# A change to a kernel

A Trainium2 kernel in Tile for eight cores. Each change is traced through the code before it is run; then its result is given, and at the end why.

## The inputs

From the reference program:

~~~python
kernel_name = 'mk_xattn_seq_d1_seqx_r2_5494d4'
~~~

The reference program's inputs, by name, type and shape, before any split over the cores:

~~~text
x: bfloat16 [8, 512, 512]
ctx_1024: bfloat16 [8, 120, 512]
L0_xattn_Wq: bfloat16 [512, 512]
L0_xattn_Wkv: bfloat16 [1024, 512]
L0_xattn_Wo: bfloat16 [512, 512]
L0_xattn_bo: bfloat16 [512]
L0_xattn_ln_q_g: bfloat16 [512]
L0_xattn_ln_q_b: bfloat16 [512]
L0_xattn_ln_kv_g: bfloat16 [512]
L0_xattn_ln_kv_b: bfloat16 [512]
L0_xattn_W1: bfloat16 [2048, 512]
L0_xattn_b1: bfloat16 [2048]
L0_xattn_W2: bfloat16 [512, 2048]
L0_xattn_b2: bfloat16 [512]
~~~

## The kernel

This version passes the check below.

~~~python
from concourse import mybir, bass
from concourse.libnrt import PhysicalAddress, get_dma_mask_from_physical, logical_to_physical_core_id
BF = mybir.dt.bfloat16
F32 = mybir.dt.float32
ALU = mybir.AluOpType
ACTF = mybir.ActivationFunctionType
AXX = mybir.AxisListType.X
AX = ("core_a", "core_b", "hbm")
D, H, HD, FF, NQ, NK = 512, 16, 32, 2048, 512, 120
EPS = 1e-5
SCALE = HD ** -0.5
def input_shard_spec():
    return {
        "x": (AX, None, None),
        "ctx_1024": (AX, None, None),
        "L0_xattn_Wkv": (AX, None),
        "L0_xattn_Wo": (AX, None),
        "L0_xattn_W1": (AX, None),
        "L0_xattn_W2": (None, AX),
    }
def kernel(tc, ins, outs):
    nc = tc.nc
    out = outs[0]
    W = {k[len("L0_xattn_"):]: v for k, v in ins.items() if k.startswith("L0_xattn_")}
    x_in, c_in = ins["x"], ins["ctx_1024"]
    groups = [list(range(8))]
    ET = mybir.EngineType
    with tc.sbuf_pool(name="sb", bufs=1) as p, tc.psum_pool(name="pS", bufs=3) as pS, \
            tc.psum_pool(name="pT", bufs=2) as pTp, tc.psum_pool(name="pG", bufs=3) as pG:
        def bank(pool, tag, dt=F32):
            return pool.tile([128, 512] if dt == F32 else [128, 1024], dt, name=tag, tag=tag)
        psS = lambda dt=F32: bank(pS, "psS", dt)
        psT = lambda dt=F32: bank(pTp, "psT", dt)
        psG = lambda dt=F32: bank(pG, "psG", dt)
        wq = p.tile([128, 4, 512], BF, name="wq")
        wkv = p.tile([128, 512], BF, name="wkv")
        wo = p.tile([64, 512], BF, name="wo")
        w1 = p.tile([128, 2, 512], BF, name="w1")
        w2 = p.tile([128, 4, 256], BF, name="w2")
        xs = p.tile([128, 4, 512], BF, name="xs")
        cs = p.tile([NK, 512], BF, name="cs")
        pr = [p.tile([8, 128], BF, name=f"pr{i}") for i in range(2)]
        pb = p.tile([16, 128], BF, name="pb")
        bo_b = p.tile([128, 512], BF, name="bo_b")
        b2_b = p.tile([128, 512], BF, name="b2_b")
        ident = p.tile([128, 128], BF, name="ident")
        mhalf = p.tile([128, 5], F32, name="mhalf")
        wkvt = p.tile([128, 4, 128], BF, name="wkvt")
        wot = p.tile([128, 4, 64], BF, name="wot")
        w1t = p.tile([128, 4, 256], BF, name="w1t")
        w2t = p.tile([128, 2, 512], BF, name="w2t")
        WQ = p.tile([128, 4, 4, 128], BF, name="WQ")
        WKV = p.tile([128, 8, 4, 128], BF, name="WKV")
        WO = p.tile([128, 8, 4, 64], BF, name="WO")
        W1 = p.tile([128, 8, 4, 256], BF, name="W1")
        W2 = p.tile([128, 8, 2, 512], BF, name="W2")
        gath = p.tile([128, 4, 8, 512], BF, name="gath")
        st = p.tile([128, 5, 6], F32, name="st")
        mv = p.tile([128, 5, 2], F32, name="mv")
        rs = p.tile([128, 5], F32, name="rs")
        xh = p.tile([128, 4, 512], BF, name="xh")
        ch = p.tile([NK, 512], BF, name="ch")
        prc = p.tile([128, 16], F32, name="prc")
        b1c = p.tile([128, 16], F32, name="b1c")
        xT = p.tile([128, 4, 512], BF, name="xT")
        cT = p.tile([128, 4, NK], BF, name="cT")
        qT = p.tile([128, 4, 512], BF, name="qT")
        kT = p.tile([128, 4, NK], BF, name="kT")
        v = p.tile([NK, 16, 33], BF, name="v")
        xb = p.tile([128, 4, 512], BF, name="xb")
        nmx = p.tile([128, 2, 2, 4, 4], BF, name="nmx")
        pT = p.tile([NK, 2, 16, 256], BF, name="pT")
        o = p.tile([128, 4, 512], BF, name="o")
        oT = p.tile([128, 4, 512], BF, name="oT")
        rden = p.tile([128, 4, 2, 8], F32, name="rden")
        x1 = p.tile([128, 4, 512], BF, name="x1")
        x1b = p.tile([128, 4, 512], BF, name="x1b")
        x1T = p.tile([128, 4, 512], BF, name="x1T")
        hT = p.tile([128, 16, 512], BF, name="hT")
        y = p.tile([128, 4, 512], BF, name="y")
        with tc.collective(replica_groups=groups, sems=10,
                           shared_outs=[t[:] for t in (WKV, WO, W1, W2, gath)]) as cc, \
                tc.manual_schedule(engines={ET.PE, ET.Activation, ET.DVE, ET.Pool}):
            wqv = W["Wq"][:, :].rearrange("(t p) c -> p t c", p=128)
            def par(eng, i, nm):
                eng.dma_start(out=pr[i // 2][4 * (i % 2):4 * (i % 2) + 4, :], in_=W[nm][:].rearrange("(a b) -> a b", b=128))
            nc.scalar.preload_act_table(ACTF.Exp)
            par(nc.gpsimd, 0, "ln_q_g")
            par(nc.gpsimd, 1, "ln_q_b")
            for t in range(2):
                nc.sync.dma_start(out=xs[:, t], in_=x_in[0, t * 128:(t + 1) * 128, :])
            nc.sync.dma_start(out=wkv[:], in_=W["Wkv"][:, :])
            nc.sync.dma_start(out=wq[:, 0:2], in_=wqv[:, 0:2])
            nc.sync.dma_start(out=cs[:], in_=c_in[0])
            nc.sync.dma_start(out=wq[:, 2:4], in_=wqv[:, 2:4])
            par(nc.sync, 2, "ln_kv_g")
            par(nc.sync, 3, "ln_kv_b")
            for t in range(2, 4):
                nc.sync.dma_start(out=xs[:, t], in_=x_in[0, t * 128:(t + 1) * 128, :])
            nc.gpsimd.memset(ident[:], 0.0)
            nc.gpsimd.affine_select(out=ident[:], in_=ident[:], compare_op=ALU.not_equal, fill=1.0, base=0,
                                    pattern=[[-1, 128]], channel_multiplier=1)
            nc.gpsimd.memset(mhalf[:], -0.5)
            nc.gpsimd.memset(v[:, :, 32:33], 1.0)
            def bcast(i, dst, src):
                inc = cc.remote_dma_broadcast_einops(
                    dst[:].rearrange("p r a b -> p r (a b)"), src[:].rearrange("p a b -> p (a b)"),
                    remote_sem=cc.sems[i], repeat="R p f -> S p R f")
                return lambda: cc.wait_inc(cc.sems[i], inc, acquire=[dst[:]])
            def stats(i, src, n):
                nc.vector.bn_stats(st[:n, i], src)
                nc.vector.bn_aggr(mv[:n, i], st[:n, i])
            def rstd(lo, hi, n):
                nc.gpsimd.tensor_scalar(rs[:n, lo:hi], mv[:n, lo:hi, 1], EPS, None, ALU.add)
                nc.gpsimd.tensor_tensor(rs[:n, lo:hi], rs[:n, lo:hi], mhalf[:n, lo:hi], ALU.pow)
            def norm(i, dst, src, n):
                nc.vector.tensor_scalar(dst, src, mv[:n, i, 0:1], rs[:n, i:i + 1], ALU.subtract, ALU.mult)
            def affine(eng, dst, src, g, b):
                if eng == "a":
                    nc.scalar.activation(dst, src, ACTF.Identity, bias=prc[:, b:b + 1], scale=prc[:, g:g + 1])
                else:
                    nc.vector.tensor_scalar(dst, src, prc[:, g:g + 1], prc[:, b:b + 1], ALU.mult, ALU.add)
            ps = psG(BF)
            for k in range(4):
                nc.tensor.transpose(ps[:, k * 128:(k + 1) * 128], wkv[:, k * 128:(k + 1) * 128], ident[:])
            nc.scalar.copy(wkvt[:].rearrange("p a b -> p (a b)"), ps[:, :512])
            def par_columns(i):
                ps = psT(BF)
                nc.tensor.transpose(ps[:, :8], pr[i][:], ident[:8, :8])
                nc.scalar.copy(prc[:, 8 * i:8 * i + 8], ps[:, :8])
            stats(0, xs[:, 0], 128)
            rstd(0, 1, 128)
            stats(1, xs[:, 1], 128)
            rstd(1, 2, 128)
            norm(0, xh[:, 0], xs[:, 0], 128)
            norm(1, xh[:, 1], xs[:, 1], 128)
            wait_kv = bcast(0, WKV, wkvt)
            stats(4, cs[:], NK)
            nc.gpsimd.dma_start(out=wo[:], in_=W["Wo"][:, :])
            nc.gpsimd.dma_start(out=w1[:], in_=W["W1"][:, :].rearrange("(t p) c -> p t c", p=128))
            rstd(4, 5, NK)
            nc.gpsimd.dma_start(out=w2[:], in_=W["W2"][:, :].rearrange("(t p) c -> p t c", p=128))
            nc.gpsimd.dma_start(out=pb[:], in_=W["b1"][:].rearrange("(a b) -> a b", b=128))
            def x_transposes(hf, pool, between):
                tl = [pool(BF) for _ in range(2)]
                for t in range(2):
                    if t:
                        between()
                    for k in range(4):
                        c0 = (k % 2) * 256 + t * 128
                        nc.tensor.transpose(tl[k // 2][:, c0:c0 + 128], xh[:, 2 * hf + t, k * 128:(k + 1) * 128], ident[:])
                return tl
            def x_evacuate(hf, tl, engs):
                for k in (0, 2, 1, 3):
                    affine(engs[k // 2], xT[:, k, hf * 256:(hf + 1) * 256], tl[k // 2][:, (k % 2) * 256:(k % 2 + 1) * 256],
                           k, 4 + k)
            def wq_transposes(m2, pool):
                ps = pool(BF)
                for mm in range(2):
                    for k in range(4):
                        nc.tensor.transpose(ps[:, (mm * 4 + k) * 128:(mm * 4 + k + 1) * 128],
                                            wq[:, 2 * m2 + mm, k * 128:(k + 1) * 128], ident[:])
                return WQ[:, 2 * m2:2 * m2 + 2], ps[:].rearrange("p (m k o) -> p m k o", m=2, k=4)
            dst, src = wq_transposes(0, psS)
            nc.scalar.copy(dst, src)
            tx = x_transposes(0, psS, lambda: par_columns(0))
            dst, src = wq_transposes(1, psG)
            x_evacuate(0, tx, "av")
            par_columns(1)
            norm(4, ch[:], cs[:], NK)
            nc.vector.tensor_copy(dst, src)
            def queries(hf, m2, eng, between=None):
                ps = psG()
                qs = slice(hf * 256, (hf + 1) * 256)
                for mm in range(2):
                    for k in (2, 3, 0, 1):
                        nc.tensor.matmul(ps[:, mm * 256:(mm + 1) * 256], lhsT=WQ[:, 2 * m2 + mm, k], rhs=xT[:, k, qs],
                                         start=k == 2, stop=k == 1)
                    if between and mm == 0:
                        between()
                dst, src = qT[:, 2 * m2:2 * m2 + 2, qs], ps[:].rearrange("p (m q) -> p m q", m=2)
                if eng == "a":
                    nc.scalar.mul(dst, src, SCALE)
                else:
                    nc.vector.tensor_scalar(dst, src, SCALE, None, ALU.mult)
            def keys(m2):
                ps = psT()
                for mm in range(2):
                    for k in range(4):
                        nc.tensor.matmul(ps[:, mm * 128:mm * 128 + NK], lhsT=WKV[:, 2 * m2 + mm, k], rhs=cT[:, k],
                                         start=k == 0, stop=k == 3)
                nc.scalar.copy(kT[:, 2 * m2:2 * m2 + 2], ps[:, :256].rearrange("p (m n) -> p m n", m=2)[:, :, :NK])
            def vals():
                ps = psG()
                for k in range(4):
                    nc.tensor.matmul(ps[:NK, :], lhsT=cT[:, k], rhs=WKV[:, 4:8, k], start=k == 0, stop=k == 3)
                nc.scalar.copy(v[:, :, :32], ps[:NK, :].rearrange("p (h d) -> p h d", h=16))
            def shard_wo():
                ps = psG(BF)
                for k in range(4):
                    nc.tensor.transpose(ps[:, k * 64:(k + 1) * 64], wo[:, k * 128:(k + 1) * 128], ident[:64, :64])
                nc.scalar.copy(wot[:].rearrange("p a b -> p (a b)"), ps[:, :256])
                return bcast(1, WO, wot)
            def shard_w1():
                ps = psG(BF)
                for k in range(4):
                    for t in range(2):
                        nc.tensor.transpose(ps[:, k * 256 + t * 128:k * 256 + (t + 1) * 128],
                                            w1[:, t, k * 128:(k + 1) * 128], ident[:])
                nc.scalar.copy(w1t[:].rearrange("p a b -> p (a b)"), ps[:])
                return bcast(2, W1, w1t)
            def shard_w2():
                ps = psG(BF)
                for f in range(2):
                    for t in range(4):
                        nc.tensor.transpose(ps[:, f * 512 + t * 128:f * 512 + (t + 1) * 128],
                                            w2[:, t, f * 128:(f + 1) * 128], ident[:])
                nc.vector.tensor_copy(w2t[:].rearrange("p a b -> p (a b)"), ps[:])
                return bcast(3, W2, w2t)
            def context():
                tl = [psT(BF), psG(BF)]
                for k in range(4):
                    nc.tensor.transpose(tl[k // 2][:, (k % 2) * 128:(k % 2) * 128 + NK], ch[:, k * 128:(k + 1) * 128],
                                        ident[:NK, :NK])
                for k in (0, 2, 1, 3):
                    affine("av"[k // 2], cT[:, k], tl[k // 2][:, (k % 2) * 128:(k % 2) * 128 + NK], 8 + k, 12 + k)
            queries(0, 0, "a", context)
            queries(0, 1, "a")
            stats(2, xs[:, 2], 128)
            rstd(2, 3, 128)
            stats(3, xs[:, 3], 128)
            rstd(3, 4, 128)
            wait_kv()
            keys(0)
            wait_o = shard_wo()
            wait_1 = shard_w1()
            nc.gpsimd.dma_start(out=bo_b[:], in_=W["bo"][:].partition_broadcast(128))
            nc.gpsimd.dma_start(out=b2_b[:], in_=W["b2"][:].partition_broadcast(128))
            pairs = [(hf, mp, jp) for hf in range(2) for mp in range(2) for jp in range(2)]
            def scores(i):
                hf, mp, jp = pairs[i]
                tl = [psS().rearrange("p (m t n) -> p m t n", m=2, t=2) for _ in range(2)]
                for mm in range(2):
                    for t in range(2):
                        q0 = hf * 256 + t * 128
                        for jj in range(2):
                            j = 2 * jp + jj
                            r = slice(32 * j, 32 * j + 32)
                            nc.tensor.matmul(tl[jj][:, mm, t, :NK], lhsT=qT[r, 2 * mp + mm, q0:q0 + 128],
                                             rhs=kT[r, 2 * mp + mm], start=True, stop=True)
                for jj in range(2):
                    nc.vector.tensor_reduce(nmx[:, hf, mp, 2 * jp + jj], tl[jj][:, :, :, :NK], axis=AXX, op=ALU.max,
                                            negate=True)
            def weights(i):
                hf, mp, jp = pairs[i]
                tl = [psT().rearrange("p (m q) -> p m q", m=2) for _ in range(2)]
                for mm in range(2):
                    for jj in range(2):
                        j = 2 * jp + jj
                        r = slice(32 * j, 32 * j + 32)
                        nc.tensor.matmul(tl[jj][:NK, mm], lhsT=kT[r, 2 * mp + mm],
                                         rhs=qT[r, 2 * mp + mm, hf * 256:(hf + 1) * 256], start=mm == 0, stop=False)
                for jj in range(2):
                    j = 2 * jp + jj
                    for c in range(4):
                        nc.tensor.matmul(tl[jj][:NK, c // 2, (c % 2) * 128:(c % 2 + 1) * 128],
                                         lhsT=nmx[:, hf, mp, j, c:c + 1].to_broadcast([128, NK]), rhs=ident[:],
                                         start=False, stop=c == 3)
                    h = 8 * mp + j
                    nc.scalar.activation(pT[:, hf, h:h + 5:4], tl[jj][:NK], ACTF.Exp)
            def values(hf, mp, pool=psG):
                pvs = []
                for t in range(2):
                    ps = pool()
                    pv = ps[:, :264].rearrange("p (h d) -> p h d", h=8)
                    pvs.append(pv)
                    for i in range(8):
                        nc.tensor.matmul(pv[:, i], lhsT=pT[:, hf, 8 * mp + i, t * 128:(t + 1) * 128], rhs=v[:, 8 * mp + i],
                                         start=True, stop=True)
                for t in range(2):
                    nc.vector.reciprocal(rden[:, 2 * hf + t, mp], pvs[t][:, :, 32])
                for t in range(2):
                    tt = 2 * hf + t
                    nc.vector.tensor_tensor(o[:, tt, mp * 256:(mp + 1) * 256].rearrange("p (h d) -> p h d", h=8),
                                            pvs[t][:, :, :32], rden[:, tt, mp].unsqueeze(2).to_broadcast([128, 8, 32]),
                                            ALU.mult)
            def o_transpose(t):
                pt = psG(BF)
                for k in range(4):
                    nc.tensor.transpose(pt[:, k * 128:(k + 1) * 128], o[:, t, k * 128:(k + 1) * 128], ident[:])
                nc.scalar.copy(oT[:, :, t * 128:(t + 1) * 128], pt[:, :512].rearrange("p (k q) -> p k q", k=4))
            def project(t):
                ps = psG()
                for m in range(4):
                    nc.tensor.matmul(ps[:], lhsT=oT[:, m, t * 128:(t + 1) * 128], rhs=WO[:, :, m], start=m == 0, stop=m == 3)
                nc.vector.tensor_tensor(x1[:, t], ps[:], xb[:, t], ALU.add)
                nc.gpsimd.tensor_tensor(x1b[:, t], x1[:, t], b2_b[:], ALU.add)
            def x1_transpose(t, eng):
                pt = psG(BF)
                for k in range(4):
                    nc.tensor.transpose(pt[:, k * 128:(k + 1) * 128], x1[:, t, k * 128:(k + 1) * 128], ident[:])
                dst, src = x1T[:, :, t * 128:(t + 1) * 128], pt[:, :512].rearrange("p (k q) -> p k q", k=4)
                if eng == "a":
                    nc.scalar.copy(dst, src)
                else:
                    nc.vector.tensor_copy(dst, src)
            norm(2, xh[:, 2], xs[:, 2], 128)
            scores(0)
            norm(3, xh[:, 3], xs[:, 3], 128)
            keys(1)
            def second():
                scores(1)
                weights(0)
            x_evacuate(1, x_transposes(1, psG, second), "av")
            for t in range(4):
                nc.gpsimd.tensor_tensor(xb[:, t], xs[:, t], bo_b[:], ALU.add)
            vals()
            scores(2)
            weights(1)
            queries(1, 0, "a")
            scores(3)
            weights(2)
            wait_2 = shard_w2()
            ps = psG(BF)
            nc.tensor.transpose(ps[:, :16], pb[:], ident[:16, :16])
            nc.scalar.copy(b1c[:], ps[:, :16])
            values(0, 0)
            scores(4)
            weights(3)
            queries(1, 1, "a")
            scores(5)
            weights(4)
            values(0, 1)
            scores(6)
            weights(5)
            o_transpose(0)
            o_transpose(1)
            scores(7)
            weights(6)
            wait_o()
            project(0)
            project(1)
            x1_transpose(0, "v")
            weights(7)
            nc.scalar.preload_act_table(ACTF.Silu)
            x1_transpose(1, "v")
            values(1, 0, psS)
            def ffn1(qs, f2):
                w = qs.stop - qs.start
                ps = psS()
                for ff in range(2):
                    for k in range(4):
                        nc.tensor.matmul(ps[:, ff * 256:ff * 256 + w], lhsT=W1[:, f2, k, ff * 128:(ff + 1) * 128],
                                         rhs=x1T[:, k, qs], start=k == 0, stop=k == 3)
                for ff in range(2):
                    f = 2 * f2 + ff
                    nc.scalar.activation(hT[:, f, qs], ps[:, ff * 256:ff * 256 + w], ACTF.Silu, bias=b1c[:, f:f + 1])
            def send(t, cols, parts):
                for arm in tc.SwitchCoreId([ET.Pool, ET.SP], n=512):
                    r = arm.logical % 8
                    base = arm.logical - r
                    phys = lambda k: logical_to_physical_core_id(base + k, arm.node_id_4)
                    me = arm.pa
                    rows = slice(t * 128, (t + 1) * 128)
                    if r == 0:
                        nc.sync.dma_start(out=out[0, rows, cols], in_=y[:, t, cols])
                    for i, lo, hi in parts:
                        sem = cc.sems[4 + i]
                        if lo <= r < hi:
                            tp = PhysicalAddress.from_phys(phys(0), arm.node_id_4)
                            cc.remote_dma(gath[:, t, r, cols], y[:, t, cols], remote_sem=sem, pid=tp.pnc,
                                          routing_id=tp.rid, dma_engine_mask=get_dma_mask_from_physical(me.phys, tp.phys))
                        elif r == 0:
                            n = sum(bin(get_dma_mask_from_physical(phys(k), me.phys)).count("1") for k in range(lo, hi))
                            cc.wait_inc(sem, n, acquire=[gath[:, t, lo:hi, cols]])
                            nc.sync.dma_start(out=out[lo:hi, rows, cols].rearrange("b p c -> p b c"),
                                              in_=gath[:, t, lo:hi, cols])
            def ffn2(t, cols, parts):
                ps = psT()
                w = cols.stop - cols.start
                for f in range(16):
                    nc.tensor.matmul(ps[:, :w], lhsT=hT[:, f, t * 128:(t + 1) * 128], rhs=W2[:, f // 2, f % 2, cols],
                                     start=f == 0, stop=f == 15)
                nc.vector.tensor_tensor(y[:, t, cols], ps[:, :w], x1b[:, t, cols], ALU.add)
                send(t, cols, parts)
            wait_1()
            first = slice(0, 256)
            ffn1(first, 0)
            values(1, 1)
            ffn1(first, 1)
            o_transpose(2)
            o_transpose(3)
            ffn1(first, 2)
            project(2)
            ffn1(first, 3)
            project(3)
            ffn1(first, 4)
            x1_transpose(2, "v")
            ffn1(first, 5)
            x1_transpose(3, "v")
            for f2 in range(6, 8):
                ffn1(first, f2)
            wait_2()
            full = slice(0, 512)
            ffn2(0, full, [(0, 1, 8)])
            ffn2(1, full, [(1, 1, 8)])
            for f2 in range(8):
                ffn1(slice(256, 384), f2)
            ffn2(2, full, [(2, 1, 8)])
            for f2 in range(8):
                ffn1(slice(384, 512), f2)
            ffn2(3, slice(0, 256), [(3, 1, 8)])
            ffn2(3, slice(256, 512), [(4, 1, 4), (5, 4, 8)])
~~~

## The check

Each version is built for the chip and then run in the instruction-level simulator with its race detector on. The run must end, and the outputs must be finite and agree with the reference within bounds. A version can fail by a data race, a semaphore race, a deadlock, NaN or inf, wrong values, a read of memory that it has not written, or a refusal by the build. The simulator fills memory that was never written with NaN and refuses most reads of bytes that still belong to an earlier tile. Tile gives a tile its slot at its first write; tiles of one tag take their slots in the order in which the code first writes them, while other ready work may be reordered; a deadlock over slots is found when the kernel is built. The race detector takes semaphore waits and drains, with what follows from them, as order. Queue order serves between TensorE's matmuls and transposes, except in the row-tile case below; on another engine it does not order a compute instruction's write after an earlier compute instruction's read, whatever the distance. It also counts as data races, when nothing orders them, two engines on one PSUM bank and 32-partition quadrant, reads included; two matmuls from different row tiles of one tiling mode into one bank and quadrant; and two Pool instructions in which different Q7 cores both read or both write the same 16 partitions, the cores being counted from each operand's start partition. A wait on an engine's compute instruction covers its earlier compute instructions. Most reads of SBUF or PSUM bytes last written under another tensor's name are refused, padding included.

## Change 1, to the kernel above

~~~diff
--- before.py
+++ after.py
@@ -68,7 +68,9 @@
         kT = p.tile([128, 4, NK], BF, name="kT")
         v = p.tile([NK, 16, 33], BF, name="v")
         xb = p.tile([128, 4, 512], BF, name="xb")
-        nmx = p.tile([128, 2, 2, 4, 4], BF, name="nmx")
+        nmx = p.tile([128, 8, 4, 32], BF, name="nmx")
+        nmT = p.tile([128, 8, 128], BF, name="nmT")
+        pick = p.tile([128, 4], BF, name="pick")
         pT = p.tile([NK, 2, 16, 256], BF, name="pT")
         o = p.tile([128, 4, 512], BF, name="o")
         oT = p.tile([128, 4, 512], BF, name="oT")
@@ -100,6 +102,7 @@
             nc.gpsimd.memset(ident[:], 0.0)
             nc.gpsimd.affine_select(out=ident[:], in_=ident[:], compare_op=ALU.not_equal, fill=1.0, base=0,
                                     pattern=[[-1, 128]], channel_multiplier=1)
+            nc.vector.memset(nmx[:], 0.0)
             nc.gpsimd.memset(mhalf[:], -0.5)
             nc.gpsimd.memset(v[:, :, 32:33], 1.0)
             def bcast(i, dst, src):
@@ -139,6 +142,7 @@
             nc.gpsimd.dma_start(out=wo[:], in_=W["Wo"][:, :])
             nc.gpsimd.dma_start(out=w1[:], in_=W["W1"][:, :].rearrange("(t p) c -> p t c", p=128))
             rstd(4, 5, NK)
+            nc.gpsimd.dma_start(out=bo_b[:], in_=W["bo"][:].partition_broadcast(128))
             nc.gpsimd.dma_start(out=w2[:], in_=W["W2"][:, :].rearrange("(t p) c -> p t c", p=128))
             nc.gpsimd.dma_start(out=pb[:], in_=W["b1"][:].rearrange("(a b) -> a b", b=128))
             def x_transposes(hf, pool, between):
@@ -169,16 +173,20 @@
             par_columns(1)
             norm(4, ch[:], cs[:], NK)
             nc.vector.tensor_copy(dst, src)
-            def queries(hf, m2, eng, between=None):
+            def queries(hf, m2, eng, between=None, half=None):
                 ps = psG()
                 qs = slice(hf * 256, (hf + 1) * 256)
                 for mm in range(2):
+                    if half is not None and mm != half:
+                        continue
                     for k in (2, 3, 0, 1):
                         nc.tensor.matmul(ps[:, mm * 256:(mm + 1) * 256], lhsT=WQ[:, 2 * m2 + mm, k], rhs=xT[:, k, qs],
                                          start=k == 2, stop=k == 1)
                     if between and mm == 0:
                         between()
                 dst, src = qT[:, 2 * m2:2 * m2 + 2, qs], ps[:].rearrange("p (m q) -> p m q", m=2)
+                if half is not None:
+                    dst, src = dst[:, half], src[:, half]
                 if eng == "a":
                     nc.scalar.mul(dst, src, SCALE)
                 else:
@@ -190,9 +198,11 @@
                         nc.tensor.matmul(ps[:, mm * 128:mm * 128 + NK], lhsT=WKV[:, 2 * m2 + mm, k], rhs=cT[:, k],
                                          start=k == 0, stop=k == 3)
                 nc.scalar.copy(kT[:, 2 * m2:2 * m2 + 2], ps[:, :256].rearrange("p (m n) -> p m n", m=2)[:, :, :NK])
-            def vals():
+            def vals(between):
                 ps = psG()
                 for k in range(4):
+                    if k == 2:
+                        between()
                     nc.tensor.matmul(ps[:NK, :], lhsT=cT[:, k], rhs=WKV[:, 4:8, k], start=k == 0, stop=k == 3)
                 nc.scalar.copy(v[:, :, :32], ps[:NK, :].rearrange("p (h d) -> p h d", h=16))
             def shard_wo():
@@ -226,6 +236,7 @@
                     affine("av"[k // 2], cT[:, k], tl[k // 2][:, (k % 2) * 128:(k % 2) * 128 + NK], 8 + k, 12 + k)
             queries(0, 0, "a", context)
             queries(0, 1, "a")
+            nc.vector.tensor_reduce(pick[:], ident[:].rearrange("p (j c) -> p c j", j=4)[:, :4, :], axis=AXX, op=ALU.max)
             stats(2, xs[:, 2], 128)
             rstd(2, 3, 128)
             stats(3, xs[:, 3], 128)
@@ -234,8 +245,6 @@
             keys(0)
             wait_o = shard_wo()
             wait_1 = shard_w1()
-            nc.gpsimd.dma_start(out=bo_b[:], in_=W["bo"][:].partition_broadcast(128))
-            nc.gpsimd.dma_start(out=b2_b[:], in_=W["b2"][:].partition_broadcast(128))
             pairs = [(hf, mp, jp) for hf in range(2) for mp in range(2) for jp in range(2)]
             def scores(i):
                 hf, mp, jp = pairs[i]
@@ -249,7 +258,7 @@
                             nc.tensor.matmul(tl[jj][:, mm, t, :NK], lhsT=qT[r, 2 * mp + mm, q0:q0 + 128],
                                              rhs=kT[r, 2 * mp + mm], start=True, stop=True)
                 for jj in range(2):
-                    nc.vector.tensor_reduce(nmx[:, hf, mp, 2 * jp + jj], tl[jj][:, :, :, :NK], axis=AXX, op=ALU.max,
+                    nc.vector.tensor_reduce(nmx[:, i, 2 * jp + jj, :4], tl[jj][:, :, :, :NK], axis=AXX, op=ALU.max,
                                             negate=True)
             def weights(i):
                 hf, mp, jp = pairs[i]
@@ -260,14 +269,22 @@
                         r = slice(32 * j, 32 * j + 32)
                         nc.tensor.matmul(tl[jj][:NK, mm], lhsT=kT[r, 2 * mp + mm],
                                          rhs=qT[r, 2 * mp + mm, hf * 256:(hf + 1) * 256], start=mm == 0, stop=False)
+                for c in range(4):
+                    for jj in range(2):
+                        j = 2 * jp + jj
+                        r = slice(32 * j, 32 * j + 32)
+                        nc.tensor.matmul(tl[jj][:NK, c // 2, (c % 2) * 128:(c % 2 + 1) * 128],
+                                         lhsT=pick[r, c:c + 1].to_broadcast([32, NK]), rhs=nmT[r, i],
+                                         start=False, stop=c == 3)
                 for jj in range(2):
-                    j = 2 * jp + jj
-                    for c in range(4):
-                        nc.tensor.matmul(tl[jj][:NK, c // 2, (c % 2) * 128:(c % 2 + 1) * 128],
-                                         lhsT=nmx[:, hf, mp, j, c:c + 1].to_broadcast([128, NK]), rhs=ident[:],
-                                         start=False, stop=c == 3)
-                    h = 8 * mp + j
+                    h = 8 * mp + 2 * jp + jj
                     nc.scalar.activation(pT[:, hf, h:h + 5:4], tl[jj][:NK], ACTF.Exp)
+            def maxima(i, pool=psG):
+                jp = pairs[i][2]
+                r = slice(64 * jp, 64 * jp + 64)
+                ps = pool(BF)
+                nc.tensor.transpose(ps[:, :128], nmx[:, i].rearrange("p j c -> p (j c)"), ident[:])
+                nc.vector.tensor_copy(nmT[r, i], ps[r, :128])
             def values(hf, mp, pool=psG):
                 pvs = []
                 for t in range(2):
@@ -294,7 +311,6 @@
                 for m in range(4):
                     nc.tensor.matmul(ps[:], lhsT=oT[:, m, t * 128:(t + 1) * 128], rhs=WO[:, :, m], start=m == 0, stop=m == 3)
                 nc.vector.tensor_tensor(x1[:, t], ps[:], xb[:, t], ALU.add)
-                nc.gpsimd.tensor_tensor(x1b[:, t], x1[:, t], b2_b[:], ALU.add)
             def x1_transpose(t, eng):
                 pt = psG(BF)
                 for k in range(4):
@@ -304,47 +320,60 @@
                     nc.scalar.copy(dst, src)
                 else:
                     nc.vector.tensor_copy(dst, src)
+            def residual(t):
+                nc.gpsimd.tensor_tensor(xb[:, t], xs[:, t], bo_b[:], ALU.add)
             norm(2, xh[:, 2], xs[:, 2], 128)
             scores(0)
             norm(3, xh[:, 3], xs[:, 3], 128)
-            keys(1)
+            residual(0)
             def second():
+                keys(1)
                 scores(1)
+                vals(lambda: maxima(0, psT))
                 weights(0)
             x_evacuate(1, x_transposes(1, psG, second), "av")
-            for t in range(4):
-                nc.gpsimd.tensor_tensor(xb[:, t], xs[:, t], bo_b[:], ALU.add)
-            vals()
+            residual(1)
+            wait_2 = shard_w2()
+            maxima(1)
             scores(2)
             weights(1)
             queries(1, 0, "a")
+            maxima(2)
             scores(3)
             weights(2)
-            wait_2 = shard_w2()
             ps = psG(BF)
             nc.tensor.transpose(ps[:, :16], pb[:], ident[:16, :16])
             nc.scalar.copy(b1c[:], ps[:, :16])
             values(0, 0)
+            queries(1, 1, "a", half=0)
+            maxima(3)
             scores(4)
             weights(3)
-            queries(1, 1, "a")
+            queries(1, 1, "a", half=1)
+            maxima(4)
             scores(5)
             weights(4)
             values(0, 1)
+            maxima(5)
             scores(6)
             weights(5)
             o_transpose(0)
             o_transpose(1)
+            maxima(6)
             scores(7)
             weights(6)
+            nc.gpsimd.dma_start(out=b2_b[:], in_=W["b2"][:].partition_broadcast(128))
             wait_o()
             project(0)
+            maxima(7)
             project(1)
             x1_transpose(0, "v")
             weights(7)
             nc.scalar.preload_act_table(ACTF.Silu)
             x1_transpose(1, "v")
             values(1, 0, psS)
+            residual(2)
+            residual(3)
             def ffn1(qs, f2):
                 w = qs.stop - qs.start
                 ps = psS()
@@ -383,10 +412,14 @@
                                      start=f == 0, stop=f == 15)
                 nc.vector.tensor_tensor(y[:, t, cols], ps[:, :w], x1b[:, t, cols], ALU.add)
                 send(t, cols, parts)
+            def bias2(t):
+                nc.gpsimd.tensor_tensor(x1b[:, t], x1[:, t], b2_b[:], ALU.add)
             wait_1()
             first = slice(0, 256)
             ffn1(first, 0)
             values(1, 1)
+            bias2(0)
+            bias2(1)
             ffn1(first, 1)
             o_transpose(2)
             o_transpose(3)
@@ -394,6 +427,8 @@
             project(2)
             ffn1(first, 3)
             project(3)
+            bias2(2)
+            bias2(3)
             ffn1(first, 4)
             x1_transpose(2, "v")
             ffn1(first, 5)
~~~

### Trace

1. Hunks in order.
   - `nmx` becomes `[128, 8, 4, 32]`. `nmT` `[128, 8, 128]` and `pick` `[128, 4]` are new SBUF tiles.
   - `nc.vector.memset(nmx[:], 0.0)` is added on VectorE.
   - The `bo_b` load moves up the Pool queue.
   - `queries` gains `half`, and `vals` gains a `between` call at k == 2.
   - `pick` is a max reduction over `ident`.
   - The loads after `shard_w1` go, and `b2_b` is now loaded before `wait_o()`.
   - `scores` writes `nmx[:, i, j, :4]`. `weights` adds the maxima with K=32 matmuls from `pick` and `nmT`. `maxima` transposes through a psG or psT bank.
   - `x1b` moves to `bias2` and `xb` to `residual`.
   - `keys(1)` and `vals` move into `second`, `shard_w2` moves earlier, and `queries(1, 1)` is split.

2. Is the arithmetic of the new maxima right? The reduction in `scores` gives `[m, t]`, so c = 2·mm + t sits at `nmx[q, i, j, c]`. The transpose puts column 32j+c on partition 32j+c, so `nmT[32j+c, i, q]` holds that negated maximum. `pick[p, c]` is the max over four blocks of `ident[p, 32*block + c]`, which is 1 exactly where p % 32 == c. With r = 32j..32j+31 the matmul gives, for every key, `nmT[32j+c, i, q]`. It lands in `tl[jj][:NK, c // 2, (c % 2) * 128...]`, which is mm = c//2 and t = c%2. For i=0, jj=1, c=3: j=1, row 35, mm=1, t=1. For i=7, jj=1, c=2: j=3, row 98, mm=1, t=0. Values are copied bf16 to bf16 and multiplied by 1 or 0, so they match the old term.

3. Are all bytes written before they are read? The transpose reads all 128 columns of `nmx[:, i]`, while `scores(i)` writes only 4 columns of two j blocks. The memset of the whole tile gives zeros elsewhere. `maxima(i)` writes only partitions 64·jp..64·jp+63 of `nmT[:, i]`. `weights(i)` reads 64·jp+32·jj..+31, inside that half for i=0 (0..63), i=3 (64..127) and i=7 (64..127). The never-written half is not read. The 28 other rows of each block are zeros, so no NaN times zero occurs.

4. Does each `maxima(i)` sit between `scores(i)` and `weights(i)`?
   - 0: `scores(0)` precedes, then within `second` maxima then `weights(0)`.
   - 1, 2: directly before `scores(2)` and `scores(3)`, with their weights after.
   - 3 follows `values(0, 0)` and precedes `weights(3)`; 4 precedes `scores(5)`, `weights(4)`.
   - 5 follows `values(0, 1)`; 6 precedes `scores(7)`, `weights(6)`; 7 is between the projections, before `weights(7)`.
   
   Tile adds the semaphores between VectorE and TensorE for each of these accesses.

5. Accumulation and row tiles. The first matmul into `tl[jj]` has `start=mm == 0`; the Trainium skill on PSUM says this clears the bits of the whole bank over the written quadrants. The mm=1 matmul then overwrites, and the pick matmuls add where bits are set. M=120 covers four quadrants throughout. Are different row tiles mixed in one bank? Bank `tl[jj]` receives `kT[r]` and `pick[r, ...]` with the same r, and the other jj has its own bank. The interleaving over jj therefore alternates banks, not row tiles within one. Successive users of a slot are parted by the Exp or the copy that reads it.

6. Slots inside `second`. `x_transposes(1, psG, second)` first writes both `tl` tiles at t=0, holding two of three psG slots. `keys(1)` takes a psT, read by ScalarE at once. `scores(1)` takes two psS of three, whose earlier tiles are released by the reduces of `scores(0)`. `vals` writes the third psG. Could its inner `maxima` ask for a fourth? It is called as `maxima(0, psT)`, so it asks for psT. `weights(0)` then needs two psT: those of `keys(1)` and `maxima(0)`, both released by copies earlier in the code. Transposes at t=1 follow and `x_evacuate` frees the pair. No PE write stands ahead of an instruction that its slot needs.

7. Engine-order cycles there. VectorE runs reduces of 0, `norm(3)`, reduces of 1, the `nmT` copy, then the evacuation. TensorE runs transposes t=0, `keys(1)`, scores 1, vals k=0,1, the nmx transpose, vals k=2,3, then weights 0. Each VectorE item needs only earlier TensorE items and conversely. Interrupting the vals group with a transpose touches another bank, so its bits are safe.

8. Later slots. psG: `shard_w2` one, each `maxima` one, `queries` one, `values` two; each is read before the next group in code. For i=3, the two `values(0, 0)` tiles, the half query tile and the maxima tile come in order; the fourth waits on the VectorE or ScalarE reads of one of the other three, which need only matmuls already ahead. Last: `maxima(7)` follows `project(0)`, whose reader is the x1 add already ahead of it.

9. The split query. half=0 writes `ps[:, 0:256]` and reads `src[:, 0]`; half=1 writes and reads columns 256:512. Neither reads its unwritten half. `scores(4)` and `scores(5)` use mp=0, served by `queries(1, 0)`. `scores(6)` needs m=2,3, and both halves stand before `scores(5)`.

10. Moved keys and values. Scores 0 and 1 have mp=0 and need `kT[:, 0:2]` from `keys(0)`; scores 2 comes after `keys(1)`. `vals` comes after `wait_kv()` and before the first `values`.

11. Pool work. `bo_b` is loaded before `residual(0)`. `project(0)`, `project(1)` follow residuals 0 and 1; `project(2)` follows residuals 2 and 3. `b2_b` is loaded before `bias2`, and all four `bias2` calls come after their `project` and before `ffn2(0, ...)`. All operands start at partition 0, so Q7 cores keep to their own partitions. `shard_w2` still uses `cc.sems[3]` with one wait, and every broadcast is issued before `wait_o()`.

12. Legality. The `nmT` copy runs on 64 partitions from 0 or 64, PSUM to SBUF, VectorE. The transpose writes 128 contiguous bf16, an even aligned run. Matmul operands both start at 32j. The `pick` reduction is a max into bf16, not an addition. A step-0 stationary operand keeps 2-byte alignment. SBUF grows by about 4 KiB on roughly 180 KiB, below the usable 208.

13. Weighing: no place led to a fault. The riskiest new access is the TensorE read of `nmT[r, i]` with accumulation into `tl[jj]`; it is closed by `nc.vector.tensor_copy(nmT[r, i], ps[r, :128])` covering both j of the pair, and by r being the same in both matmul sets. The next risk, slots in `second`, is closed by `maxima(0, psT)`. The forecast is a pass.

Verdict before the run: it passes the check (chance of passing: 88 in 100).

### Result

The version passed the check.

## Why change 1 passed

A near version deadlocked:

~~~text
concourse.bass_interp.DeadlockException: Deadlock detected!
Tile psG_361 (needed by I-362, InstMatmult from kernel.py::286) is waiting for a slot of tag 'psG' (without tag= or offset=, a tile's tag is its name) of pool 'pG' (bufs=3); all of that tag's slots are held by psG_330, psG_331, psG_358.
If the tiles on a line above must be live at the same time, raise bufs= for their tag or give some of them another tag.
Core 0, ins I-363, InstTensorCopy from kernel.py::287 deadlocked waiting for instruction I-362, InstMatmult from kernel.py::286 to complete in instruction I-363
[cut]
~~~

From that version to this one:

~~~diff
--- before.py
+++ after.py
@@ -280,8 +280,8 @@
                     h = 8 * mp + 2 * jp + jj
                     nc.scalar.activation(pT[:, hf, h:h + 5:4], tl[jj][:NK], ACTF.Exp)
-            def maxima(i):
+            def maxima(i, pool=psG):
                 jp = pairs[i][2]
                 r = slice(64 * jp, 64 * jp + 64)
-                ps = psG(BF)
+                ps = pool(BF)
                 nc.tensor.transpose(ps[:, :128], nmx[:, i].rearrange("p j c -> p (j c)"), ident[:])
                 nc.vector.tensor_copy(nmT[r, i], ps[r, :128])
@@ -330,5 +330,5 @@
                 keys(1)
                 scores(1)
-                vals(lambda: maxima(0))
+                vals(lambda: maxima(0, psT))
                 weights(0)
             x_evacuate(1, x_transposes(1, psG, second), "av")
~~~

The likeliest break is the transpose that `maxima(0)` puts inside `vals`. At that moment the two tiles of `x_transposes(1, psG, second)` are live, because the t=1 transposes and `x_evacuate` come after `second`. The `vals` tile is live too, since its `scalar.copy` needs the k=2 and k=3 matmuls. Pool `pG` has three `psG` slots, so all are taken.

The near version wrote `ps = psG(BF)` in `maxima`. Its message names a fourth tile, `psG_361`, needed by I-362, while `psG_330`, `psG_331` and `psG_358` hold the slots. These are the two x tiles and the `vals` tile: every earlier `psG` tile has its reader ahead in the code, and the gap from 358 to 361 fits the two `vals` matmuls, k=0 and k=1. I-362 stands ahead on TensorE of the k=2 and k=3 matmuls and the t=1 transposes, which the reads that release them need, and I-363, the copy into `nmT`, waits on I-362.

`vals(lambda: maxima(0, psT))` takes the tile from the other pool. Its two `psT` slots then serve `keys(1)` and `maxima(0)`, and both are released by copies that need nothing later. The rule is the stated check's slot rule plus `bufs=3` in the code and the message, with TensorE's order fixed as written by `tc.manual_schedule`. The build stopped there, so nothing reached a chip.

The trace in hindsight. The forecast was right. Step 6 decided it: it counted three `psG` holders, asked about a fourth, and closed it with `maxima(0, psT)`. Step 13 ranked this second, behind `nmT`.

Step 6 has one false detail: "whose earlier tiles are released by the reduces of `scores(0)`". `psS` has three slots and `scores(0)` holds two, so one of the two tiles of `scores(1)` can take the third slot, last used before `scores(0)` and freed by `x_evacuate(0)` or the earlier `WQ` copy. Only the other must need a reduce of `scores(0)`. The conclusion stands.

The other numbers recount correctly, including growth of about 4 KiB on about 180 KiB. The pass settles, for the simulator, the row-tile and unwritten-byte doubts of steps 3 and 5.

To carry over. When a change nests a new PSUM tile inside a callback, count the tiles of that tag still live at the call against `bufs`, and check whether their releasing instructions stand behind the new one on TensorE.
